# A change to a kernel

A Trainium2 kernel in raw Bass for eight cores. Each change is traced through the code before it is run; then its result is given, and at the end why.

## The inputs

From the reference program:

~~~python
kernel_name = 'mk_recurrent_d2_jaxref_1024_7e9f06'
~~~

The reference program's inputs, by name, type and shape, before any split over the cores:

~~~text
L0_attn_x: float32 [8, 4096, 1024]
L0_attn_a_param: float32 [1024]
L0_attn_w_in: float32 [8, 128, 128]
L0_attn_b_in: float32 [8, 128]
L0_attn_w_a: float32 [8, 128, 128]
L0_attn_b_a: float32 [8, 128]
L0_ffn_W1: float32 [4096, 1024]
L0_ffn_b1: float32 [4096]
L0_ffn_W2: float32 [1024, 4096]
L0_ffn_b2: float32 [1024]
L1_attn_ln_gamma: float32 [1024]
L1_attn_ln_beta: float32 [1024]
L1_attn_W_in: float32 [1024, 4232]
L1_attn_b_in: float32 [4232]
L1_attn_A_log: float32 [8]
L1_attn_D_skip: float32 [8]
L1_attn_dt_bias: float32 [8]
L1_attn_W_out: float32 [2048, 1024]
L1_attn_b_out: float32 [1024]
L1_ffn_w_gate: int32 [3072, 1024]
L1_ffn_w_up: int32 [3072, 1024]
L1_ffn_w_down: int32 [1024, 3072]
~~~

## The kernel

This version passes the check below. Parts that the changes do not touch are left out, as marked.

~~~python
import numpy as np
import concourse.bass as bass
import concourse.mybir as mybir
from concourse.bass_utils import run_bass_kernel_spmd
F32 = mybir.dt.float32
BF16 = mybir.dt.bfloat16
I32 = mybir.dt.int32
AF = mybir.ActivationFunctionType
ALU = mybir.AluOpType
AX = mybir.AxisListType
T = 4096
D = 1024
NB = 8
NC = 32
KEEP = 11264 + 192
# ... lines 16 to 33 left out
    def do(self, f, *toks, tok=True):
        self.items.append((f, self.due([t for t in toks if t is not None]), tok))
        if tok:
            self.n += 1
            return (self.sem, self.n)
        return None
# ... lines 40 to 59 left out
class Prog:
    def __init__(self, nc):
# ... lines 62 to 64 left out
        self.PE = Queue(self.sem("s_pe"), False)
        self.DVE = Queue(self.sem("s_dve"), True)
        self.ACT = Queue(self.sem("s_act"), True)
        self.POOL = Queue(self.sem("s_pool"), False)
        self.SP = Queue(self.sem("s_sp"), False)
    def sem(self, name):
        return self.nc.alloc_semaphore(name)
    def slot(self, name):
        s = Slot(self.sem("d_" + name))
        self.slots.append(s)
        return s
    def dma(self, q, slot, out, in_, *toks):
        slot.n += 1
        sem = slot.sem
        q.do(lambda e: e.dma_start(out=out, in_=in_).then_inc(sem, 16), *toks, tok=False)
        return (sem, 16 * slot.n)
    def all_done(self):
        out = [q.last() for q in (self.PE, self.DVE, self.ACT, self.POOL)]
        return [t for t in out + [s.tok() for s in self.slots] if t is not None]
    def fence(self, queues=None):
        toks = self.all_done()
        for q in queues or (self.PE, self.DVE, self.ACT, self.POOL, self.SP):
# ... lines 87 to 89 left out
        self.nc, self.at, self.end = nc, at, end
    def get(self, name, shape, dt):
        size = int(np.prod(shape[1:])) * (2 if dt == BF16 else 4)
        at = (self.at + 31) // 32 * 32
        assert at + size <= self.end, f"{name}: {at + size - self.end} bytes too many"
        self.at = at + size
        return self.nc.alloc_sbuf_tensor_at(name, shape, dt, offset=at)
def build():
    nc = bass.Bass("TRN2", target_bir_lowering=False)
    P = Prog(nc)
    PE, DVE, ACT, POOL, SP = P.PE, P.DVE, P.ACT, P.POOL, P.SP
# ... lines 101 to 118 left out
    h1_d = dmid("h1", [2 * NB, 128, 32, 256], BF16)
    gt_d = dmid("gt", [NB, 8, 128, 2, 512], F32)
    x1_d = dmid("x1", [T, D], F32)
    x1T_d = dmid("x1t", [NB, 128, 8, 512], F32)
    st_d = dmid("st", [NB, 12, 128], F32)
    xn_d = dmid("xn1", [NB, 128, 8, 512], BF16)
    z_d = dmid("zs", [NC, 128, 16, 128], BF16)
    xs_d = dmid("xs", [NC, 128, 2048], BF16)
# ... lines 127 to 133 left out
    WB = base + KEEP
    X0 = WB + 32 * 4096
    N0 = X0 + 24 * 1024 + 32
    T0 = N0 + 16 * 1024
    S0 = T0 + 8 * 1024
    G0 = S0 + 16 * 1024
    def at(name, shape, dt, offset):
        return nc.alloc_sbuf_tensor_at(name, shape, dt, offset=offset)
    raw = [at(f"raw{k}", [128, 1024], F32, WB + 4096 * k) for k in range(32)]
    WW = at("WW", [128, 32, 2048], BF16, WB)
    WWf = at("WWf", [128, 32, 1024], F32, WB)
    Lh = [at(f"Lh{k}", [128, 1024], BF16, WB + 4096 * k) for k in range(32)]
    Hh = [at(f"Hh{k}", [128, 1024], BF16, WB + 4096 * k + 2048) for k in range(32)]
    psum = [nc.alloc_psum_tensor(f"ps{i}", [128, 512], F32) for i in range(8)]
# ... lines 148 to 154 left out
    bz, dsk, cst, a_par = cons[:, 64:81], cons[:, 81:89], cons[:, 89:93], cons[:, 93:101]
# ... lines 156 to 176 left out
    xt = [at(f"xt{i}", [128, 1024], F32, X0 + 4096 * i) for i in range(6)]
    xnT = [at(f"xnT{i}", [128, 8, 512], BF16, N0 + 8192 * i) for i in range(2)]
    thx = [at(f"thx{i}", [128, 2, 512], F32, T0 + 4096 * i) for i in range(2)]
    thx0 = [at(f"thx0_{i}", [128, 2, 512], F32, o) for i, o in enumerate((
        X0 + 16384, X0 + 20480, N0 + 8192, N0 + 12288, btok_at, ws_at))] + thx
# ... lines 182 to 192 left out
    s_c = P.slot("const")
    s_x = [P.slot(f"x{i}") for i in range(6)]
    s_w1 = [P.slot(f"w1_{i}") for i in range(32)]
    xtok = {}
    xfree = [None] * 6
    def a_load(n):
        if n < NC:
            i = n % 6
            xtok[n] = P.dma(SP, s_x[i], xt[i][:], x[n * 128:(n + 1) * 128, :], xfree[i])
    w1_tok = []
    for n in range(4):
        a_load(n)
# ... lines 205 to 209 left out
    s_gw = P.slot("gw")
    t_gw = P.dma(POOL, s_gw, gw.rearrange("p h j -> p (h j)"), gw_d)
    t = POOL.do(lambda g: g.memset(idf[:], 1.0))
    t_id = POOL.do(lambda g: g.affine_select(
        idf[:], idf[:], pattern=[[1, 128]], base=0, channel_multiplier=-1,
        compare_op=ALU.is_equal, fill=0.0), t)
    POOL.do(lambda g: g.memset(onesf[:], 1.0))
    POOL.do(lambda g: g.memset(mhalf[:], -0.5))
    t = POOL.do(lambda g: g.memset(tri[:], 1.0))
    t = POOL.do(lambda g: g.affine_select(
        tri[:], tri[:], pattern=[[1, 128]], base=0, channel_multiplier=-1,
        compare_op=ALU.is_ge, fill=0.0), t)
    t_const = POOL.do(lambda g: g.tensor_copy(idb[:], idf[:]), t_id)
# ... lines 223 to 227 left out
    def w1_sum(k):
# ... lines 229 to 233 left out
        else:
            t = DVE.do(lambda v: v.tensor_reduce(acc[:, k:k + 1], raw[k][:], axis=AX.X, op=ALU.add,
                                                 apply_absolute_value=True), w1_tok[k])
        t_abs.append(t)
    def w_total(a0, a1, toks):
        return DVE.do(lambda v: v.tensor_reduce(acc[:, 33:34], acc[:, a0:a1], axis=AX.X, op=ALU.add), *toks)
# ... lines 240 to 253 left out
    def w1_tern(k, c0, n, H, *toks):
        src = raw[k][:, c0:c0 + n]
        t = ACT.do(lambda s: s.activation(H, src, AF.Sign, bias=thr[:, 0:1]), *toks)
# ... lines 257 to 262 left out
    s_gt = [P.slot(f"gt{i}") for i in range(8)]
# ... lines 264 to 266 left out
    def a_stat(b, tt):
        n = b * 4 + tt
        i = n % 6
        for hf in range(2):
            t = DVE.do(lambda v, hf=hf: v.bn_stats(
                bst[:, tt, hf, :], xt[i][:, hf * 512:(hf + 1) * 512]), xtok[n])
        return DVE.do(lambda v: v.bn_aggr(mv[:, tt, :], bst[:, tt].rearrange("p a c -> p (a c)")), t)
    def a_rstd(t):
        t = DVE.do(lambda v: v.tensor_scalar_add(ve[:], mv[:, :, 1], EPS), t)
        return POOL.do(lambda g: g.tensor_tensor(rs[:], ve[:], mhalf[:, 0:4], op=ALU.pow), t, t_const)
    def a_apply(b, t_rs):
        for tt in range(4):
            n = b * 4 + tt
            i = n % 6
            lnx[n] = DVE.do(lambda v, tt=tt, i=i: v.tensor_scalar(
                xt[i][:], xt[i][:], mv[:, tt, 0:1], rs[:, tt:tt + 1],
                op0=ALU.subtract, op1=ALU.mult), t_rs)
    def a_trans(b, k):
        bk = 3 + k % 3
        for tt in range(4):
            n = b * 4 + tt
            t = PE.do(lambda e, tt=tt, n=n: e.transpose(
                psum[bk][:, tt * 128:(tt + 1) * 128], xt[n % 6][:, k * 128:(k + 1) * 128], idf[:]),
                pf[bk], lnx[n], t_const)
            if k == 7:
                xfree[n % 6] = t
        tr_evac[(b, k)] = ACT.do(lambda s: s.activation(xnT[b % 2][:, k, :], psum[bk][:], AF.Copy),
                                 t, xnT_free[b % 2], *(xn1_free if b == 1 else ()))
    def a_gates(b, k):
        j = k % 2
        G, fr = (thx[j], thx_free[j]) if b else (thx0[k], None)
        bk = 3 + k % 3
        for gi in (1, 0):
            gate_tok[gi] = PE.do(lambda e, gi=gi: e.matmul(
                psum[6 + gi][:], gw[:, gi * 8 + k, :], xnT[b % 2][:, k, :], start=True, stop=True),
                t_gw, tr_evac[(b, k)], pf[6 + gi])
        th = {}
        for gi in (1, 0):
            th[gi] = pf[6 + gi] = ACT.do(lambda s, gi=gi: s.activation(
                G[:, 1 - gi, :], psum[6 + gi][:], AF.Tanh, scale=0.5,
                bias=bcol[:, 8 * gi + k:8 * gi + k + 1]), gate_tok[gi], fr, t_par)
        t1 = DVE.do(lambda v: v.tensor_scalar(G[:, 0, :], G[:, 0, :],
                                              par[:, 40 + k:41 + k], 1.0, op0=ALU.max, op1=ALU.add), th[1], t_par)
        t2 = pf[bk] = DVE.do(lambda v: v.scalar_tensor_tensor(
            G[:, 1, :], G[:, 1, :], 1.0, psum[bk][:], op0=ALU.add, op1=ALU.mult), th[0])
        if b:
            thx_free[j] = gt_tok[(b, k)] = P.dma(POOL, s_gt[j], gt_d[b, k], G[:], t1, t2)
        else:
            gt0[k] = (t1, t2)
# ... lines 316 to 318 left out
    s_h = [P.slot(f"h{i}") for i in range(3)]
    t_w1 = {}
    def a_ffn(b, ft):
        n = b * 32 + ft
        i = n % 3 if b < NB - 1 else ft % 8
        for dc in range(8):
            w = (t_w1h[(ft // 4, dc)] if ft < 8 else t_w1[(ft // 8, dc)], tr_evac[(b, dc)]) + ((pf[i],) if dc == 0 else ())
            t = PE.do(lambda e, dc=dc: e.matmul(
                psum[i][:], Lh[(ft // 8) * 8 + dc][:, (ft % 8) * 128:(ft % 8 + 1) * 128], xnT[b % 2][:, dc, :],
                start=(dc == 0), stop=(dc == 7)), *w, tok=(dc == 7))
        j = (n // 2) % 3
        pf[i] = ACT.do(lambda s: s.activation(
            hst[j][:, :, ft % 2, :], psum[i].rearrange("p (c t) -> p c t", t=256), AF.Gelu,
            bias=b1s[:, ft:ft + 1]), t, hst_free[j])
        if ft % 2:
            f0 = ft - 1
            hst_free[j] = P.dma(SP, s_h[j], h1_d[b * 2:(b + 1) * 2, :, f0:f0 + 2, :].rearrange("c p f t -> p c (f t)"),
                                hst[j].rearrange("p c f t -> p c (f t)"), pf[i])
        if ft == 31:
            xnT_free[b % 2] = t
            h1st[b] = list(hst_free)
        if b == NB - 1 and ft in (7, 15):
            h1_free[ft // 8] = t
    s_w2 = [P.slot(f"w2{i}") for i in range(2)]
# ... lines 343 to 347 left out
    def a_w2load(n):
        if n < 64:
            f = n % 32
            w2_tok[n] = P.dma(POOL, s_w2[n % 2], wst[n % 2][:], W2T[f * 128:(f + 1) * 128, :], *w2free[n % 2])
    def a_w2():
# ... lines 353 to 355 left out
        if n == 32 and w2["thr"] is None:
            w2["thr"] = w_threshold(2, 7, w2["sum"])
# ... lines 358 to 362 left out
        if n < 32:
            t = DVE.do(lambda v: v.tensor_reduce(
                acc[:, f:f + 1], wst[i][:], axis=AX.X, op=ALU.add, apply_absolute_value=True), td)
            w2free[i] = (t,)
            t_w2a.append(t)
            if n == 31:
                w2["sum"] = w_total(0, 32, t_w2a)
# ... lines 370 to 380 left out
    t = ACT.do(lambda s: s.activation(pc(1), pc(1), AF.Ln, bias=1.0), t)
# ... lines 382 to 392 left out
    for k in range(2, 32):
# ... lines 394 to 398 left out
        if k == 7:
            a_apply(0, t_rs)
            a_trans(0, 0)
        if k > 7 and k % 3 == 2:
            j = (k - 8) // 3
            if j < 7:
                a_trans(0, j + 1)
            a_gates(0, j)
    hst_free = list(junk_free)
    for k in range(8):
        gt_tok[(0, k)] = P.dma(POOL, s_gt[(k + 2) % 8], gt_d[0, k], thx0[k][:], *gt0[k], w1_tok[31])
# ... lines 410 to 412 left out
    for n in range(4, 8):
        a_load(n)
# ... lines 415 to 428 left out
    sv = [at("sv0", [128, 8, 512], F32, X0), at("sv1", [128, 8, 512], F32, S0)]
    gv = [at(f"gv{i}", [128, 512], F32, X0 + 16384 + 2048 * i) for i in range(2)]
    cl = [at("cl0", [128, 514], F32, X0 + 20480), at("cl1", [128, 514], F32, G0 + 2176)]
    rd = at("rd", [128, 512], F32, X0 + 22560)
    h1s = [WW[:, 8 * i:8 * i + 8, 0:1024] for i in range(2)]
    xr = [at(f"xr{i}", [128, 512], F32, T0 + 2048 * i) for i in range(3)]
    rd3 = at("rd3", [128, 512], F32, T0 + 6144)
    mG = Mem(nc, G0, END)
    wtl = mG.get("wtl", [128, 8, 136], BF16)
    gv += [at(f"gv{i}", [128, 512], F32, WB + 4096 * (26 + i)) for i in (2, 3)]
    rdl = [rd] + [at(f"rd{i}", [128, 512], F32, WB + 4096 * (29 + i)) for i in (1, 2)] + [rd3]
    s_gv = [P.slot(f"gv{i}") for i in range(4)]
    s_sv = [[P.slot(f"sv{i}_{j}") for j in range(2)] for i in range(2)]
# ... lines 442 to 444 left out
    rec_tok, scar_tok = {}, {}
# ... lines 446 to 452 left out
    def b_gvload(n):
        if n < NB * 8:
            i = gvi(n)
            gv_tok[n] = P.dma(SP, s_gv[i], gv[i][:], gt_d[n // 8, n % 8, :, 0, :], *gv_free[i], gt_tok[divmod(n, 8)])
    def b_svload(n):
        if n < NB * 8:
# ... lines 459 to 464 left out
    def b_recI(n):
        if n < NB * 8:
            ci_tok[n] = POOL.do(lambda g: g.tensor_copy(cl[n % 2][:, 0:2], car[:, n % 8, :]),
                                *cl_free[n % 2], car_tok[n % 8])
    def b_recA(n):
# ... lines 470 to 475 left out
        car_tok[k] = POOL.do(lambda g: g.tensor_copy(car[:, k, :], L[:, 512:514]), tc)
# ... lines 477 to 480 left out
    def b_recM(n):
        G = gv[gvi(n)]
        ta, tr = rex[n]
        ta = ACT.do(lambda s: s.activation(G[:], G[:], AF.Ln, scale=-0.25, bias=zq[:, 1:2]), ta, t_q)
        ta = ACT.do(lambda s: s.activation(G[:], G[:], AF.Exp, scale=0.5), ta)
        rex[n] = (ta, tr)
    def b_recC(n):
        b, k = divmod(n, 8)
        G, r, i = gv[gvi(n)], rdl[rdi(n)], rdi(n)
        S = sv[b % 2][:, k, :]
# ... lines 491 to 495 left out
        rec_tok[n] = rd_free[i] = DVE.do(lambda v: v.tensor_tensor_scan(
            S, r[:], S, init, op0=ALU.mult, op1=ALU.add), tm, tr, scar_tok.get(n - 8))
        scar_tok[n] = POOL.do(lambda g: g.tensor_copy(scar[:, k:k + 1], S[:, 511:512]), rec_tok[n],
                              gt_tok[(0, 5)])
    s_h1 = [P.slot(f"h1l{i}") for i in range(2)]
    h1_tok = {}
    s_xr = [P.slot(f"xr{i}") for i in range(3)]
    s_xo = [P.slot(f"xo{i}") for i in range(3)]
# ... lines 504 to 506 left out
    def b_load(n):
        if n < 2 * NB:
            h1_tok[n] = P.dma(SP, s_h1[n % 2], h1s[n % 2], h1_d[n].rearrange("p (a f) t -> p a (f t)", a=8),
                              h1_free[n % 2], *h1st[n // 2])
# ... lines 511 to 513 left out
    def b_early(q):
        if q == 0:
            free = tuple(xfree)
            gv_free[0] = gv_free[1] = sv_free[0][0] = sv_free[0][1] = free
            rd_free[0] = xfree[(NB * 4 - 1) % 6]
            cl_free[0] = free
            cl_free[1] = (gate_tok[0],)
            rd_free[3] = thx_free[1]
            xr_free[0] = xr_free[1] = thx_free[0]
            xr_free[2] = thx_free[1]
            b_recI(0)
            b_recI(1)
            for n in (0, 1):
                b_gvload(n)
                b_svload(n)
        if q in (1, 4, 7, 10):
            k = 2 * (q // 3)
            for step in (b_recA, b_recM, b_recC):
                step(k)
                step(k + 1)
            b_recI(k + 2)
            b_recI(k + 3)
            if k < 6:
# ... lines 537 to 544 stand in the diff
            b_load(1)
    for b in range(NB):
        nxt = b + 1 < NB
        for q in range(16):
            if b == 0 and q < 12:
                w1_next(8 + 2 * q)
                w1_next(9 + 2 * q)
            if b == 0 and q == 15:
                w2free = [tuple(sgn_free), tuple(sgn_free)]
# ... lines 554 to 560 stand in the diff
                if q - late == 2:
# ... lines 562 to 573 stand in the diff
                b_early(q)
            a_ffn(b, 2 * q)
            a_ffn(b, 2 * q + 1)
    assert w2["n"] == 64
    endA = (PE.last(), DVE.last())
    sv_free[1] = [tuple(hst_free) + w2free[0] + w2free[1] + (lt_free[0],)] * 2
    gv_free[2] = gv_free[3] = endA
    rd_free[1] = rd_free[2] = endA[0]
    def winp(dc, c0, n):
        if c0 >= 4096:
            return wtl[:, dc, c0 - 4096:c0 - 4096 + n]
        q, c = divmod(c0, 1024)
        if q == 2:
            return wn[dc][:, c:c + n]
        return Lh[(24 + dc if dc < 4 else 8 + dc, dc, 0, 16 + dc)[q]][:, c:c + n]
    wn = [at(f"wn{i}", [128, 1024], BF16, N0 + 2048 * i) for i in range(8)]
    s_wr = [P.slot("winx"), P.slot("winz")]
    win_todo = [(dc, q) for q in (4, 3, 2) for dc in range(8)] + [(dc, 0) for dc in range(4)]
    win_todo += [(dc, 1) for dc in range(8)] + [(dc, 0) for dc in range(4, 8)]
    def b_winload(*toks):
# ... lines 594 to 596 left out
        win["t"] = P.dma(POOL, s_wr[q < 2], winp(dc, c0, n), Win[dc * 128:(dc + 1) * 128, c0:c0 + n], *endA, *toks)
# ... lines 598 to 600 left out
    def b_down(g):
# ... lines 602 to 604 left out
        for e in range(2):
            fb = 2 * p + e
            for f in range(32):
                t = PE.do(lambda q, f=f, fb=fb, e=e: q.matmul(
                    psum[bk][:, e * 256:(e + 1) * 256], Hh[f][:, fb * 128:(fb + 1) * 128], H[:, f // 4, f % 4, :],
# ... lines 610 to 614 left out
    def b_silu(g):
        p = g % 4
        bk = g % 6
        for e in range(2):
            sl = slice(e * 256, (e + 1) * 256)
            pf[bk] = ACT.do(lambda s, e=e, sl=sl: s.activation(
                psum[bk][:, sl], psum[bk][:, sl], AF.Silu, bias=b2c[:, 2 * p + e:2 * p + e + 1]), dn_tok[g])
    def b_tail(g):
        hb, p = divmod(g, 4)
        b, half = divmod(hb, 2)
        bk = g % 6
        S = sv[b % 2][:, 2 * p:2 * p + 2, half * 256:(half + 1) * 256]
        n = b * 8 + 2 * p
        tm = pf[bk] = DVE.do(lambda v: v.tensor_mul(S, S, psum[bk].rearrange("p (e t) -> p e t", e=2)),
                             pf[bk], rec_tok[n], rec_tok[n + 1], scar_tok[n], scar_tok[n + 1])
        X = xr[g % 3].rearrange("p (e t) -> p e t", e=2)
        ta = DVE.do(lambda v: v.tensor_add(X, X, S), tm, xr_tok[g])
        if half and p % 2:
            sv_free[b % 2][p // 2] = (ta,)
        xr_free[g % 3] = xo_tok[g] = P.dma(POOL, s_xo[g % 3], x1T_d[b, :, 2 * p:2 * p + 2, half * 256:(half + 1) * 256],
                                           X, ta)
# ... lines 636 to 645 stand in the diff
    mG = Mem(nc, G0 + 2176, END)
    R = [mG.get(f"R{i}", [128, 128], F32) for i in range(3)]
    Bw = mG.get("Bw", [128, 8, 64], BF16)
    sst = at("sst", [128, 4, 8, 6], F32, sst_at)
    srow = at("srow", [12, 128], F32, di_at)
    smv = at("smv", [128, 4, 2], F32, sst_at + 768)
    ssm = at("ssm", [128, 2, 4], F32, sst_at + 800)
    st12 = at("st12", [128, 3, 4], F32, sst_at + 832)
    def uTk(b, k):
        if b % 2 == 0:
            return uT0[:, k, :]
        return Lh[8 + k // 2][:, (k % 2) * 512:(k % 2) * 512 + 512]
    lnq = [("s", b, k, 5 + (b * 8 + k) % 4) for b in range(2) for k in range(8)]
    lnq += [("a", 0, k, k % 4) for k in range(8)]
    for b in range(NB):
        if b + 2 < NB:
            lnq += [("s", b + 2, k) for k in range(8)]
        if b + 1 < NB:
            lnq += [("a", b + 1, k) for k in range(8)]
# ... lines 665 to 678 stand in the diff
    def c_load():
        j = xq_n[0]
        if j >= len(lnq):
            return
        xq_n[0] += 1
        _, b, k, i = lnq[j]
        xq_tok[j] = P.dma(POOL, s_xq[i], xq[i][:], x1T_d[b, :, k, :], *xq_free[i],
                          *(xo_tok[b * 8 + h * 4 + k // 2] for h in range(2)))
    def c_stat():
        j = xq_n[1]
        xq_n[1] += 1
        kind, b, k, i = lnq[j]
        assert kind == "s"
        bk = 6 + k % 2
        for c in range(4):
            t = PE.do(lambda e, c=c: e.transpose(psum[bk][:, c * 128:(c + 1) * 128],
                                                 xq[i][:, c * 128:(c + 1) * 128], idf[:]),
                      xq_tok[j], pf[bk], tok=(c == 3))
# ... lines 697 to 700 left out
        xq_free[i] = (P.dma(POOL, s_xw[i], x1_d[b * 512:(b + 1) * 512, k * 128:(k + 1) * 128].rearrange(
            "(c p) f -> p c f", p=128), xq[i].rearrange("p (c f) -> p c f", f=128), t),)
        x1_tok[b] = x1_tok.get(b, ()) + xq_free[i]
    def c_rowa(b):
# ... lines 705 to 707 left out
        sl = slice(b * 4, (b + 1) * 4)
        t0 = DVE.do(lambda v: v.tensor_copy(st12[:, 0, :], smv[:, :, 0]), t)
        DVE.do(lambda v: v.tensor_copy(mu_all[:, sl], smv[:, :, 0]))
        DVE.do(lambda v: v.tensor_scalar_add(ssm[:, 0, :], smv[:, :, 1], EPS))
        t = DVE.do(lambda v: v.tensor_scalar(ssm[:, 1, :], smv[:, :, 1], 1.0 + EPS, EPS * EPS,
                                             op0=ALU.mult, op1=ALU.add))
        t = POOL.do(lambda g: g.tensor_tensor(st12[:, 1:3, :].rearrange("p a c -> p (a c)"),
                                              ssm.rearrange("p a c -> p (a c)"), mhalf[:], op=ALU.pow), t)
        return t0, t
    def c_rowb(b, t0, t):
        sl = slice(b * 4, (b + 1) * 4)
        DVE.do(lambda v: v.tensor_copy(r_all[:, sl], st12[:, 1, :]), t)
        t = PE.do(lambda e: e.transpose(psum[7][0:12, 0:128], st12.rearrange("p a c -> p (a c)"), idf[:]),
                  t, t0, pf[7])
        t = pf[7] = DVE.do(lambda v: v.tensor_copy(srow[:], psum[7][0:12, 0:128]), t, st_tok.get(b - 1),
                           gt_tok[(0, 5)])
        st_tok[b] = P.dma(POOL, s_row[0], st_d[b], srow[:], t)
    def c_rowl(b):
        row_tok[b] = P.dma(POOL, s_row[1], rows.rearrange("p a t -> p (a t)"),
                           bass.AP(st_d.tensor, b * 1536, [[0, 128], [1, 1536]]), st_tok[b], *row_free[0])
    def c_app():
        j = xq_n[1]
        xq_n[1] += 1
# ... lines 731 to 747 stand in the diff
    b_svload(9)
    s_bx = P.slot("bx")
    for n in (8, 9):
        b_recA(n)
    for n in (8, 9):
        b_recM(n)
    b_recI(10)
    b_recI(11)
    for i in range(NC):
        m = 2 * i + 8
        last = i - (NC - 4)
        if i:
            b_silu(2 * i - 2)
            b_silu(2 * i - 1)
        if m + 2 < NB * 8:
            b_recA(m + 2)
            b_recA(m + 3)
            b_recM(m + 2)
# ... lines 766 to 768 left out
        if i % 2 == 0 and i > 1:
            b_load(i // 2 + 1)
# ... lines 771 to 773 left out
        if m < NB * 8:
            b_recC(m)
            b_recC(m + 1)
            for n in (m + 4, m + 5):
                b_gvload(n)
            for n in (m + 2, m + 3):
                b_svload(n)
        if i:
            b_xload(2 * i + 1)
            b_xload(2 * i + 2)
        if last == 0:
            free = sv_free[0][0] + sv_free[0][1] + (rec_tok[NB * 8 - 1],)
            xq_free[0:4] = [free] * 4
            row_free[0] = xb_free[0] = xb_free[1] = uT_free[0] = free
            c_rowl(0)
            for _ in range(4):
                c_load()
            t_bx = P.dma(SP, s_bx, WWf[:, 28:32, 0:512], bass.AP(binx.tensor, 0, [[0, 128], [512, 4], [1, 512]]),
                         rec_tok[NB * 8 - 1])
# ... lines 793 to 806 stand in the diff
                c_load()
        b_down(2 * i + 1)
        if last < 0 and len(win_todo) > 16:
            t = b_winload()
            if len(win_todo) == 16:
                t_winx = t
        elif i >= 26 and len(win_todo) > 12:
            b_winload(*(xq_free[5] + xq_free[6] + xq_free[7] + xq_free[8]))
        if last >= 2:
            for _ in range(4):
                b_winload(dn_tok[2 * (NC - 2) - 1])
    for e in range(2):
        b_silu(2 * NC - 2 + e)
    for e in range(2):
        b_tail(2 * NC - 2 + e)
    while win_todo:
# ... lines 823 to 830 stand in the diff
        tiles = (Hh, Lh)[half]
        return tiles[3 * dc + c // 1024][:, c % 1024:c % 1024 + 128]
    gu_todo = [(half, dc, i) for half in range(2) for dc in range(8) for i in range(4)]
    s_gu = [P.slot("gu0"), P.slot("gu1")]
    t_gu = [None, None]
    def gu_load(*toks):
        half, dc, i = gu_todo.pop(0)
        src, c0, n, tile, d0 = ((wgT, 0, 1024, 0, 0), (wgT, 1024, 512, 1, 0),
                                (wuT, 0, 512, 1, 512), (wuT, 512, 1024, 2, 0))[i]
        t_gu[half] = P.dma(POOL, s_gu[half], (Hh, Lh)[half][3 * dc + tile][:, d0:d0 + n],
                           src[dc * 128:(dc + 1) * 128, half * 1536 + c0:half * 1536 + c0 + n], *toks)
    mbn = [0]
    def c_bank():
# ... lines 844 to 853 stand in the diff
        i = c_bank()
        for dc in range(8):
            t = PE.do(lambda e, dc=dc: e.matmul(psum[i][0:8, :], winp(dc, 4224, 8), uTk(b, dc),
                                                start=(dc == 0), stop=(dc == 7)),
                      uT_tok[b], pf[i], t_winx, tok=(dc == 7))
        t = pf[i] = DVE.do(lambda v: v.tensor_copy(dts, psum[i][0:8, :]), t, *dts_free[0])
        dt_tok[b] = P.dma(SP, s_dt, dt_d[b * 4:(b + 1) * 4].rearrange("c h t -> h c t"),
                          dts.rearrange("h (c t) -> h c t", t=128), t)
        dts_free[0] = (dt_tok[b],)
        i2 = c_bank()
        for dc in range(8):
            t = PE.do(lambda e, dc=dc: e.matmul(psum[i2][:], winp(dc, 4096, 128), uTk(b, dc),
# ... lines 866 to 872 stand in the diff
    def c_btok(b):
        for tt in range(4):
            c = b * 4 + tt
            t = PE.do(lambda e, tt=tt, c=c: e.transpose(psbt[:, tt * 64:(tt + 1) * 64],
                                                        Bf[:, c * 128:(c + 1) * 128], idb[0:64, 0:64]),
                      bc_tok[b], pf[5], tok=(tt == 3))
        pf[5] = btk_tok[b] = DVE.do(lambda v: v.tensor_copy(
# ... lines 880 to 886 stand in the diff
                      pf[i], t_win, tok=(dc == 7))
        pe_t = t
        pf[i] = ACT.do(lambda s: s.activation(
            zst[j][:, :, ft % 2, :], psum[i].rearrange("p (c t) -> p c t", t=128), AF.Silu,
            bias=bz[:, ft:ft + 1]), t, *z_free[j])
        if ft % 2:
# ... lines 893 to 902 stand in the diff
            t = PE.do(lambda e, dc=dc: e.matmul(psum[i][:], uTk(b, dc)[:, tt * 128:(tt + 1) * 128],
# ... lines 904 to 915 stand in the diff
        c0 = g * 16
        sl = P.slot(f"mid{g}")
        t = P.dma(SP, sl, R[0][:], dt_d[c0:c0 + 16].rearrange("c h t -> (c h) t"),
                  *[dt_tok[b] for b in range(g * 4, g * 4 + 4)], *R_free[0])
        yield
        t = DVE.do(lambda v: v.tensor_scalar_add(R[0][:], R[0][:], cst[:, 0:1]), t, t_bdt)
        t1 = ACT.do(lambda s: s.activation(R[1][:], R[0][:], AF.Abs), t)
        t1 = ACT.do(lambda s: s.activation(R[1][:], R[1][:], AF.Exp, scale=-1.0), t1)
        t1 = ACT.do(lambda s: s.activation(R[1][:], R[1][:], AF.Ln, bias=1.0), t1)
        yield
        t = DVE.do(lambda v: v.scalar_tensor_tensor(R[0][:], R[0][:], 0.0, R[1][:], op0=ALU.max, op1=ALU.add), t1)
        t1 = DVE.do(lambda v: v.tensor_scalar(R[1][:], R[0][:], cst[:, 3:4], None, op0=ALU.mult), t, t_nA)
        zer = bass.AP(zq[:].tensor, 0, [[2, 128], [0, 128]])
        tL = DVE.do(lambda v: v.tensor_tensor_scan(R[2][:], R[1][:], zer, 0.0, op0=ALU.add, op1=ALU.add), t1)
        t_mid[("L", g)] = P.dma(SP, sl, L_d[c0:c0 + 16].rearrange("c h t -> (c h) t"), R[2][:], tL)
        t = DVE.do(lambda v: v.tensor_scalar_max(R[0][:], R[0][:], 1e-18), t)
        yield
        t = ACT.do(lambda s: s.activation(R[0][:], R[0][:], AF.Ln), t)
        tp = DVE.do(lambda v: v.tensor_sub(R[0][:], R[2][:], R[0][:]), t, tL)
        tw = ACT.do(lambda s: s.activation(R[1][:], R[0][:], AF.Exp, scale=-1.0, bias=R[2][:, 127:128]), tp)
# ... lines 936 to 946 left out
        i2 = bank()
        t = PE.do(lambda e: e.matmul(psum[i2][:, 0:128], onesf[0:1, :], drow, start=True, stop=True), t, pf[i2])
        dv = psum[i2][:, 0:128].rearrange("p (c j e) -> p c j e", j=4, e=2)
        DVE.do(lambda v: v.tensor_copy(decS[0:64, c0:c0 + 16, :], dv[0:64, :, :, 0]), t)
        t_mid[g] = pf[i2] = DVE.do(lambda v: v.tensor_copy(decS[64:128, c0:c0 + 16, :], dv[64:128, :, :, 1]))
        R_free[0] = (t_mid[g], t_mid[("L", g)])
        yield
    xg = [at("xg0", [128, 8, 512], BF16, X0), at("xg1", [128, 8, 512], BF16, N0)]
    Lb = [at("Lb0", [128, 8, 128], F32, X0 + 8192), at("Lb1", [128, 8, 128], F32, N0 + 8192)]
    xsc = [at("xsc0", [128, 2048], BF16, X0 + 12288), at("xsc1", [128, 2048], BF16, N0 + 12288)]
    zc = [at("zc0", [128, 16, 128], BF16, X0 + 16384), at("zc1", [128, 16, 128], BF16, T0)]
    yst = [at("yst0", [128, 16, 128], BF16, X0 + 20480), at("yst1", [128, 16, 128], BF16, T0 + 4096)]
    def hi(k):
        return WB + 4096 * k + 2048
    def lo(k):
        return WB + 4096 * k
    Mx = [at(f"Mx{i}", [128, 8, 128], BF16, hi(24 + i)) for i in range(2)]
    Cx = at("Cx", [128, 4, 2, 128], BF16, hi(26))
    sct = at("sct", [128, 8, 128], BF16, hi(27))
    eL = at("eL", [128, 4, 128], F32, hi(28))
    stf = [at(f"stf{i}", [128, 512], F32, hi(29 + i)) for i in range(2)]
# ... lines 968 to 977 stand in the diff
    def d_load(c):
        if c >= NC:
            return
        i = c % 2
        sc_tok[c] = (
            P.dma(SP, s_sc[i][0], Lb[i][:], bass.AP(L_d.tensor, c * 1024, [[0, 128], [1, 1024]]).rearrange(
                "p (h t) -> p h t", t=128), *sc_free[i][0], t_mid[("L", c // 16)]),
            P.dma(SP, s_sc[i][1], xsc[i][:], xs_d[c], *sc_free[i][1], *xs_tok[c]),
            P.dma(SP, s_sc[i][2], zc[i][:], z_d[c], *sc_free[i][2], *z_tok[c // 4]))
    mx_tok, mx_free = {}, [None, None]
    el_tok, el_free = {}, [None]
    cx_free, bw_free, sct_free = [None], [None], [None]
    ready = {}
    def d_decay(c):
        i = c % 2
        g, cc = c // 16, c % 16
        for e in range(2):
            src = Lb[i].rearrange("p (j e) t -> p j e t", e=2)[64 * e:64 * e + 64, :, e, :]
            t = ACT.do(lambda s, e=e, src=src: s.activation(eL[64 * e:64 * e + 64], src, AF.Exp),
                       sc_tok[c][0], el_free[0])
        el_tok[c] = t
        for h in range(8):
            t = DVE.do(lambda v, h=h: v.tensor_scalar(
                Lb[i][:, h, :], Lb[i][:, h, :], LpT[g][:, cc * 8 + h:cc * 8 + h + 1], 80.0,
                op0=ALU.subtract, op1=ALU.min), sc_tok[c][0], t_mid[g], t)
        t = ACT.do(lambda s: s.activation(Mx[i][:], Lb[i][:], AF.Exp), t, mx_free[i])
        mx_tok[c] = t
        sc_free[i][0] = (t,)
    def d_prep(c):
        i = c % 2
        g, cc = c // 16, c % 16
        sl = slice(c * 128, (c + 1) * 128)
        t = PE.do(lambda e: e.matmul(psum[7][:, 0:128], Bf[:, sl], CC[0:64, sl], start=True, stop=True), pf[7])
        t = pf[7] = DVE.do(lambda v: v.tensor_mul(BCm[:], psum[7][:, 0:128], tri[:]), t)
        bcb = bass.AP(BCm[:].tensor, 0, [[128, 128], [0, 8], [1, 128]])
        t = mx_free[i] = DVE.do(lambda v: v.tensor_mul(sct[:], Mx[i][:], bcb), t, mx_tok[c], sct_free[0])
        t1 = DVE.do(lambda v: v.tensor_add(sct[:], sct[:], DI[:]), t)
# ... lines 1015 to 1026 stand in the diff
    yt, y_tok = {}, {}
    def d_ypair(c, j):
        i = c % 2
        bk = 4 + j % 2
        X = xsc[i]
        for hf in range(2):
            PE.do(lambda q, hf=hf: q.matmul(
                psum[bk][:, hf * 256:(hf + 1) * 256], stb[:, j * 256 + hf * 128:j * 256 + (hf + 1) * 128],
                Cx[:, j].rearrange("p e t -> p (e t)"), start=True, stop=False),
                ready[c][1], stb_tok[0], pf[bk], tok=False)
            for e in range(2):
                h = 2 * j + e
                t = PE.do(lambda q, h=h, hf=hf, e=e: q.matmul(
                    psum[bk][:, hf * 256 + e * 128:hf * 256 + (e + 1) * 128],
                    X[:, h * 256 + hf * 128:h * 256 + (hf + 1) * 128], sct[:, h, :], start=False, stop=(e == 1)),
                    ready[c][0], sc_tok[c][1], tok=(e == 1 and hf == 1))
        def by_head(a):
            return a[:, 4 * j:4 * j + 4, :].rearrange("p (e f) t -> p f e t", e=2)
# ... lines 1045 to 1048 left out
        if j == 3:
            cx_free[0] = sct_free[0] = t
            sc_free[i][2] = (pf[bk],)
            y_tok[c] = P.dma(POOL, s_y[i], y_d[c], yst[i][:], pf[bk])
            yst_free[i] = (y_tok[c],)
    def d_state(c, q):
        i = c % 2
        X = xsc[i]
        for j in (2 * q, 2 * q + 1):
            for e in range(2):
                h = 2 * j + e
                t = PE.do(lambda p, h=h, e=e, j=j: p.matmul(
                    psum[6][64 * e:64 * e + 64, (j % 2) * 256:(j % 2 + 1) * 256], Bw[:, h, :],
                    X[:, h * 256:(h + 1) * 256], start=True, stop=True), ready[c][2], sc_tok[c][1], pf[6])
        for j in (2 * q, 2 * q + 1):
            S = stf[q][:, (j % 2) * 256:(j % 2 + 1) * 256]
# ... lines 1065 to 1067 left out
        if q == 1:
            bw_free[0] = t
            sc_free[i][1] = (t,)
            DVE.do(lambda v: v.tensor_copy(stb[:, 0:512], stf[0][:]), pf[6], yt[c])
            stb_tok[0] = DVE.do(lambda v: v.tensor_copy(stb[:, 512:1024], stf[1][:]))
    s_xg = [P.slot(f"xg{i}") for i in range(2)]
    xg_tok, xg_free = {}, [(), ()]
    def g_load(n):
        if n < 2 * NB:
            b = n % NB
            xg_tok[n] = P.dma(SP, s_xg[n % 2], xg[n % 2].rearrange("p k t -> p (k t)"),
                              xn_d[b].rearrange("p k t -> p (k t)"), *xg_free[n % 2], *xn_tok[b])
    for b in range(NB):
        c_small(b)
        for q in range(32):
            if q % 2 == 0 and (b + 2 < NB if q < 16 else b + 1 < NB):
                if q < 16:
                    c_stat()
                else:
                    c_app()
                c_load()
# ... lines 1089 to 1099 stand in the diff
                c_xs(b, q // 4, q % 4)
            else:
                c_z(b, q - 16)
            if q == 1:
# ... lines 1104 to 1110 stand in the diff
                    d_load(0)
                    g_load(0)
                if q == 4:
                    for h in range(8):
                        t_di = DVE.do(lambda v, h=h: v.tensor_scalar_mul(DI[:, h, :], idf[:], dsk[:, h:h + 1]),
                                      t_const, st_tok[NB - 1])
                if q == 8:
# ... lines 1118 to 1123 stand in the diff
                next(mid)
# ... lines 1125 to 1130 stand in the diff
    s_wo = P.slot("wo")
    wd = Hh[0:24]
    wo = [Lh[k] for k in (28, 29, 30, 31)]
    wo.append(at("wo_g", [128, 1024], BF16, G0))
    wo.append(at("wo_x", [128, 1024], BF16, X0 + 6144))
    wo += [Hh[24], Hh[25]] + [Lh[k] for k in range(8)]
    wd_todo = list(range(24))
    wo_todo = list(range(16))
    hgs_free = [()] * 3
    sg_free = [None, None]
    s_hg = [P.slot(f"hg{i}") for i in range(3)]
    hg_tok = {}
    gcnt = [0]
    def g_ft(p, b, ft):
        n = p * NB + b
        X = xg[n % 2]
        i = gcnt[0] % 2
        j = (gcnt[0] // 2) % 3
        gcnt[0] += 1
        for dc in range(8):
            t = PE.do(lambda e, dc=dc: e.matmul(psum[i][:], gu(p, 0, dc, ft), X[:, dc, :],
# ... lines 1152 to 1155 left out
        for dc in range(8):
            t = PE.do(lambda e, dc=dc: e.matmul(psum[2 + i][:], gu(p, 1, dc, ft), X[:, dc, :],
                                                start=(dc == 0), stop=(dc == 7)), pf[2 + i], tok=(dc == 7))
        pf[2 + i] = sg_free[i] = DVE.do(lambda v: v.tensor_mul(
            hgs[j][:, :, ft % 2, :], sg[i].rearrange("p (c t) -> p c t", t=128),
            psum[2 + i].rearrange("p (c t) -> p c t", t=128)), t, ts, *hgs_free[j])
        if ft % 2:
            f0 = p * 12 + ft - 1
            t2 = P.dma(POOL, s_hg[j], hg_d[b * 4:(b + 1) * 4, :, f0:f0 + 2, :].rearrange("c p f t -> p c (f t)"),
                       hgs[j].rearrange("p c f t -> p c (f t)"), pf[2 + i])
            hgs_free[j] = (t2,)
        if ft == 11:
            xg_free[n % 2] = (t,)
            hg_tok[n] = hgs_free[0] + hgs_free[1] + hgs_free[2]
    hl = [at(f"hl{i}", [128, 24, 128], BF16, o) for i, o in enumerate((X0, X0 + 8192, N0 + 8192))]
    yl = [at(f"yl{i}", [128, 16, 128], BF16, o) for i, o in enumerate((X0 + 16384, X0 + 20480, T0))]
    xl = [at(f"xl{i}", [128, 1024], F32, o) for i, o in enumerate((S0, S0 + 4096, T0 + 4096))]
# ... lines 1173 to 1175 left out
    s_e = [[P.slot(f"e{i}_{j}") for j in range(4)] for i in range(3)]
# ... lines 1177 to 1180 left out
    def e_loadh(n):
        e_tok[(1, n)] = P.dma(SP, s_e[n % 3][1], hl[n % 3][:], hg_d[n], *e_free[n % 3][1],
                              *hg_tok[n // 4], *hg_tok[NB + n // 4])
# ... lines 1184 to 1186 left out
    def wo_load(*toks):
        f = wo_todo.pop(0)
        wot["t"] = P.dma(POOL, s_wo, wo[f][:], Wo[f * 128:(f + 1) * 128, :], *toks)
    wot = {}
    d_load(1)
    for n in range(2 * NB):
        p, b = n // NB, n % NB
        g_load(n + 1)
        if n == 2 * NB - 1:
            e_free[0][1] = xg_free[0]
            e_loadh(0)
        for q in range(2):
# ... lines 1199 to 1226 left out
            elif NB <= n < NB + 4:
                for _ in range(3):
                    fd = wd_todo.pop(0)
                    t_wd = P.dma(POOL, s_wd, wd[fd][:], wdT[fd * 128:(fd + 1) * 128, :], *endP)
            if c == NC - 2:
# ... lines 1232 to 1238 left out
                s_bo = P.slot("bo")
# ... lines 1240 to 1243 left out
                wo_load(mx_free[0])
        if n == NB - 1:
# ... lines 1246 to 1262 left out
    def e_down(n, hf):
# ... lines 1264 to 1266 left out
        sl = slice(hf * 512, (hf + 1) * 512)
        for f in range(24):
            td = PE.do(lambda e, f=f: e.matmul(psum[bd][:], hl[i][:, f, :], wd[f][:, sl],
# ... lines 1270 to 1274 left out
    def e_out(n, hf):
# ... lines 1276 to 1278 left out
        sl = slice(hf * 512, (hf + 1) * 512)
        for f in range(16):
            to = PE.do(lambda e, f=f: e.matmul(psum[bo_][:], yl[i][:, f, :], wo[f][:, sl],
# ... lines 1282 to 1286 left out
        X = xl[i][:, sl]
        t = DVE.do(lambda v: v.tensor_scalar(sx[k][:], X, mu_all[:, n:n + 1], r_all[:, n:n + 1],
                                             op0=ALU.subtract, op1=ALU.mult), e_tok[(2, n)], *sx_free[k])
        t = DVE.do(lambda v: v.tensor_add(sx[k][:], sx[k][:], bo[:, sl]), t, t_bo)
# ... lines 1291 to 1295 left out
        t = DVE.do(lambda v: v.tensor_add(X, X, sx[k][:]), t)
        sx_free[k] = (t,)
        if n == NC - 1:
            P.dma(SP, P.slot(f"last{hf}"), out[n * 128:(n + 1) * 128, sl], X, t)
        elif hf:
            t = P.dma(POOL, s_e[i][3], out[n * 128:(n + 1) * 128, :], xl[i][:], t)
# ... lines 1302 to 1312 left out
    with nc.Block() as block:
        @block.gpsimd
        def _(e):
            POOL.play(e)
# ... lines 1317 to 1361 left out
~~~

## The check

Each version is built for the chip and then run in the instruction-level simulator with its race detector on. The run must end, and the outputs must be finite and agree with the reference within bounds. A version can fail by a data race, a semaphore race, a deadlock, NaN or inf, wrong values, a read of memory that it has not written, or a refusal by the build. The simulator fills memory that was never written with NaN and refuses most reads of bytes that still belong to an earlier tile.

## Change 1, to the kernel above

~~~diff
--- before.py
+++ after.py
@@ -537,8 +537,9 @@
                 for n in (k + 2, k + 3):
                     b_gvload(n)
                     b_svload(n)
+        if q == 8:
+            b_load(0)
         if q == 11:
-            b_load(0)
             for g in range(3):
                 b_xload(g)
         if q == 14:
@@ -554,7 +555,7 @@
                 a_w2load(0)
                 a_w2load(1)
             if nxt:
-                late = 3 if b == 0 else 0
+                late = 2 if b == 0 else 0
                 if q - late in (1, 2):
                     a_stat(b + 1, 2 * (q - late) - 2)
                     t_st = a_stat(b + 1, 2 * (q - late) - 1)
@@ -562,12 +563,15 @@
                     t_rs = a_rstd(t_st)
                 if q - late == 4:
                     a_apply(b + 1, t_rs)
-                if 7 <= q - late // 2 <= 14:
-                    a_gates(b + 1, q - late // 2 - 7)
-                if 6 <= q - late // 2 <= 13:
-                    a_trans(b + 1, q - late // 2 - 6)
-                if q in (3, 5, 14, 15):
-                    a_load((b + 2) * 4 + (3, 5, 14, 15).index(q))
+                if b == 1 and q == 0:
+                    a_gates(1, 7)
+                if 7 <= q - late <= 14:
+                    a_gates(b + 1, q - late - 7)
+                if 6 <= q - late <= 13:
+                    a_trans(b + 1, q - late - 6)
+                for i, ql in enumerate((3, 5, 14 if b else 15, 15)):
+                    if q == ql:
+                        a_load((b + 2) * 4 + i)
             if b >= 1 and q % 4 != 2:
                 a_w2()
             if not nxt:
@@ -636,10 +640,12 @@
     xq = [at(f"xq{i}", [128, 512], F32, o) for i, o in enumerate(
         (X0, X0 + 2048, X0 + 4096, X0 + 6144, T0 + 6144, *(WB + 4096 * k for k in range(24, 28))))]
     rows = at("rows", [128, 3, 512], F32, X0 + 8192)
-    xb = [at(f"xb{i}", [128, 512], BF16, X0 + 14336 + 1024 * i) for i in range(2)]
+    xb = [at(f"xb{i}", [128, 512], BF16, o) for i, o in enumerate(
+        (X0 + 14336, X0 + 15360, WB + 4096 * 29 + 2048, WB + 4096 * 29 + 3072))]
     uT0 = at("uT0", [128, 8, 512], BF16, X0 + 16384)
-    zst = [at(f"zst{i}", [128, 4, 2, 128], BF16, T0 + 2048 * i) for i in range(2)]
-    xst = [at(f"xst{i}", [128, 512], BF16, T0 + 4096 + 1024 * i) for i in range(2)]
+    zst = [at(f"zst{i}", [128, 4, 2, 128], BF16, o) for i, o in enumerate((T0, T0 + 2048, WB + 4096 * 25 + 2048))]
+    xst = [at(f"xst{i}", [128, 512], BF16, o) for i, o in enumerate(
+        (WB + 4096 * 31 + 2048, WB + 4096 * 31 + 3072, T0 + 4096, T0 + 5120))]
     dts = at("dts", [128, 512], F32, S0)[64:72, :]
     Bf = at("Bf", [64, T], BF16, S0)
     CC = at("CC", [128, T], BF16, S0 + 8192)
@@ -665,14 +671,14 @@
     lnq = [e if len(e) == 4 else e + ((n - 24) % 5,) for n, e in enumerate(lnq)]
     s_xq = [P.slot(f"xq{i}") for i in range(9)]
     s_xw = [P.slot(f"xw{i}") for i in range(9)]
-    s_xb = [P.slot(f"xb{i}") for i in range(2)]
+    s_xb = [P.slot(f"xb{i}") for i in range(4)]
     s_row = [P.slot("row0"), P.slot("row1")]
     xq_free = [()] * 9
     xq_tok = {}
     xq_n = [0, 0]
     x1_tok, xn_tok, row_tok, st_tok = {}, {}, {}, {}
     row_free, st_prev = [()], [None]
-    xb_free = [(), ()]
+    xb_free = [()] * 4
     sst_tok = {}
     uT_tok = {}
     uT_free = [(), ()]
@@ -731,17 +737,17 @@
         kind, b, k, i = lnq[j]
         assert kind == "a"
         X, U = xq[i], uTk(b, k)
+        i2 = k % 4 if b else k % 2
         t = DVE.do(lambda v: v.tensor_sub(X[:], X[:], rows[:, 0, :]), xq_tok[j], row_tok[b])
-        tx = DVE.do(lambda v: v.tensor_mul(xb[k % 2][:], X[:], rows[:, 1, :]), t, *xb_free[k % 2])
+        tx = DVE.do(lambda v: v.tensor_mul(xb[i2][:], X[:], rows[:, 1, :]), t, *xb_free[i2])
         tu = DVE.do(lambda v: v.tensor_mul(U, X[:], rows[:, 2, :]), *uT_free[b % 2])
         xq_free[i] = (tu,)
         if k == 7:
             row_free[0] = (tu,)
         uT_tok[b] = ACT.do(lambda s: s.activation(U, U, AF.Identity, scale=gam[:, k:k + 1], bias=bet[:, k:k + 1]), tu)
-        t = P.dma(POOL, s_xb[k % 2], xn_d[b, :, k, :], xb[k % 2][:], tx)
-        xb_free[k % 2] = (t,)
-        if k > 5:
-            xn_tok[b] = xb_free[0] + xb_free[1]
+        xb_free[i2] = (P.dma(POOL, s_xb[i2], xn_d[b, :, k, :], xb[i2][:], tx),)
+        if k == 7:
+            xn_tok[b] = sum(xb_free, ())
     for n in range(8, 12):
         b_gvload(n)
     b_svload(8)
@@ -793,14 +799,14 @@
         if 6 <= i < 9:
             c_load()
         b_down(2 * i)
+        if i in (18, 26):
+            c_rowb((i - 18) // 8, *ln_t)
         if i in (17, 25):
             ln_t = c_rowa((i - 17) // 8)
         if 9 <= i < 25:
             c_stat()
             if i < 22:
                 c_load()
-        if i in (18, 26):
-            c_rowb((i - 18) // 8, *ln_t)
         if last > 0:
             for _ in range((3, 3, 2)[last - 1]):
                 c_app()
@@ -823,8 +829,9 @@
         b_winload(PE.last())
     t_win = win["t"]
     endB = (PE.last(), DVE.last(), ACT.last()) + tuple(xr_free)
-    xq_free[4] = endB
-    uT_free[1] = endB
+    endBc = endB[:3]
+    xq_free[4] = (rec_tok[NB * 8 - 1],)
+    uT_free[1] = xb_free[2] = xb_free[3] = endBc
     c_rowl(1)
     def gu(half, which, dc, ft):
         c = which * 1536 + ft * 128
@@ -844,10 +851,10 @@
         i = mbn[0] % 5
         mbn[0] += 1
         return i
-    s_z = [P.slot(f"z{i}") for i in range(2)]
-    xst_free = [endB, endB]
-    s_xs = [P.slot(f"xs{i}") for i in range(2)]
-    dts_free = [endB]
+    s_z = [P.slot(f"z{i}") for i in range(3)]
+    xst_free = [endBc, endBc, endB, endB]
+    s_xs = [P.slot(f"xs{i}") for i in range(4)]
+    dts_free = [endBc]
     s_dt = P.slot("dt")
     dt_tok, bc_tok, btk_tok, z_tok, xs_tok = {}, {}, {}, {}, {}
     def c_small(b):
@@ -866,7 +873,7 @@
                                                 start=(dc == 0), stop=(dc == 7)),
                       pf[i2], tok=(dc == 7))
         sl = slice(b * 512, (b + 1) * 512)
-        ACT.do(lambda s: s.activation(Bf[:, sl], psum[i2][0:64, :], AF.Identity, bias=bz[0:64, 16:17]), t, *endB)
+        ACT.do(lambda s: s.activation(Bf[:, sl], psum[i2][0:64, :], AF.Identity, bias=bz[0:64, 16:17]), t, *endBc)
         ACT.do(lambda s: s.activation(CC[0:64, sl], psum[i2][64:128, :], AF.Identity, bias=bz[64:128, 16:17]))
         bc_tok[b] = pf[i2] = ACT.do(lambda s: s.activation(CC[64:128, sl], psum[i2][64:128, :], AF.Identity,
                                                            bias=bz[64:128, 16:17]))
@@ -880,7 +887,7 @@
             Btok[:, b * 4:(b + 1) * 4, :].rearrange("p c n -> p (c n)"), psbt[:, 0:256]), t)
     def c_z(b, ft):
         i = c_bank()
-        j = (ft // 2) % 2
+        j = (ft // 2 + 8 * b) % 3
         for dc in range(8):
             t = PE.do(lambda e, dc=dc: e.matmul(psum[i][:], winp(dc, ft * 128, 128), uTk(b, dc),
                                                 start=(dc == 0), stop=(dc == 7)),
@@ -893,10 +900,10 @@
             t = P.dma(SP, s_z[j], z_d[b * 4:(b + 1) * 4, :, ft - 1:ft + 1, :].rearrange("c p f t -> p c (f t)"),
                       zst[j].rearrange("p c f t -> p c (f t)"), pf[i])
             z_free[j] = (t,)
-            z_tok[b] = z_free[0] + z_free[1]
+            z_tok[b] = sum(z_free, ())
         if ft == 15:
             uT_free[b % 2] = (pe_t,)
-    z_free = [endB, endB]
+    z_free = [endB] * 3
     def c_xs(b, tt, fb):
         i = c_bank()
         for dc in range(8):
@@ -904,12 +911,12 @@
                                                 winp(dc, 2048 + fb * 512, 512),
                                                 start=(dc == 0), stop=(dc == 7)),
                       pf[i], tok=(dc == 7))
-        j = fb % 2
+        j = fb
         pf[i] = DVE.do(lambda v: v.tensor_add(xst[j][:], psum[i][:], WWf[:, 28 + fb, 0:512]),
                        t, *xst_free[j], t_bx)
         t = P.dma(SP, s_xs[j], xs_d[b * 4 + tt, :, fb * 512:(fb + 1) * 512], xst[j][:], pf[i])
         xst_free[j] = (t,)
-        xs_tok[b * 4 + tt] = (xst_free[0] + xst_free[1])
+        xs_tok[b * 4 + tt] = sum(xst_free, ())
     t_mid = {}
     R_free = [endB]
     def c_mid(g, bank):
@@ -968,10 +975,7 @@
     stb = at("stb", [128, 1024], BF16, hi(31))
     sg = [at(f"sg{i}", [128, 512], BF16, lo(24) + 1024 * i) for i in range(2)]
     hgs = [at(f"hgs{i}", [128, 4, 2, 128], BF16, lo(25 + i)) for i in range(3)]
-    DVE.do(lambda v: v.memset(stf[0][:], 0.0), endB[0])
-    DVE.do(lambda v: v.memset(stf[1][:], 0.0))
-    DVE.do(lambda v: v.memset(Cx[:], 0.0))
-    t_st0 = DVE.do(lambda v: v.memset(stb[:], 0.0))
+    t_cx0 = DVE.do(lambda v: v.memset(Cx[:], 0.0), endB[0])
     s_sc = [[P.slot(f"sc{i}_{j}") for j in range(3)] for i in range(2)]
     sc_tok = {}
     sc_free = [[()] * 3 for _ in range(2)]
@@ -1015,12 +1019,12 @@
         for e in range(2):
             ccb = bass.AP(CC[:].tensor, 64 * e * T + c * 128, [[T, 64], [0, 4], [1, 128]])
             t2 = el_free[0] = DVE.do(lambda v, e=e, ccb=ccb: v.tensor_mul(
-                Cx[64 * e:64 * e + 64, :, e, :], eL[64 * e:64 * e + 64], ccb), el_tok[c], cx_free[0], t_st0)
+                Cx[64 * e:64 * e + 64, :, e, :], eL[64 * e:64 * e + 64], ccb), el_tok[c], cx_free[0], t_cx0)
         btb = bass.AP(Btok[:].tensor, c * 64, [[NC * 64, 128], [0, 8], [1, 64]])
         wtb = bass.AP(wsT[g][:].tensor, cc * 8, [[128, 128], [1, 8], [0, 64]])
         t3 = DVE.do(lambda v: v.tensor_mul(Bw[:], btb, wtb), bw_free[0], btk_tok[c // 4])
         ready[c] = (t1, t2, t3)
-    stb_tok = [t_st0]
+    stb_tok = [None]
     st_free = [None]
     yst_free = [(), ()]
     s_y = [P.slot(f"y{i}") for i in range(2)]
@@ -1089,11 +1093,11 @@
             if b + 2 < NB:
                 if q == 18:
                     ln_t = c_rowa(b + 2)
-                if q == 22:
+                if q == 27:
                     c_rowb(b + 2, *ln_t)
                 if q == 31:
                     c_rowl(b + 2)
-            if b < 2 and q % 2 == 0 or b == 0 and q < 16:
+            if 0 < b < NB - 1 and q % 5 == 3:
                 if gu_todo and gu_todo[0][0] == 0:
                     gu_load(endB[0])
             if q < 16:
@@ -1104,7 +1108,7 @@
                 c_btok(b)
             if b == NB - 1:
                 if q == 0:
-                    free = row_free[0] + xb_free[0] + xb_free[1] + uT_free[0]
+                    free = row_free[0] + sum(xb_free, ()) + uT_free[0]
                     xg_free[0] = free
                     sc_free[0] = [free] * 3
                     yst_free[0] = free
@@ -1118,6 +1122,10 @@
                     d_decay(0)
                 if q == 16:
                     d_prep(0)
+                if q == 24:
+                    DVE.do(lambda v: v.memset(stf[0][:], 0.0), *xb_free[2], *xb_free[3])
+                    DVE.do(lambda v: v.memset(stf[1][:], 0.0))
+                    stb_tok[0] = DVE.do(lambda v: v.memset(stb[:], 0.0), *xst_free[0], *xst_free[1])
             if b == 4 and q % 5 == 2 and q < 30:
                 if q == 2:
                     mid = c_mid(0, c_bank)
@@ -1125,6 +1133,7 @@
     assert gu_todo[0][0] == 1
     endC = (PE.last(), DVE.last(), ACT.last()) + z_tok[NB - 1] + xs_tok[NC - 1]
     xg_free[1] = (PE.last(),)
+    mx_free[1] = z_free[2][0]
     sc_free[1] = [endC] * 3
     yst_free[1] = endC
     s_wd = P.slot("wd")
~~~

### Trace

1. Hunks in order.
- `b_load(0)` moves from q 11 to q 8.
- Block 0 uses `late = 2`. `a_gates(1, 7)` moves to b 1, q 0, and the third `a_load` of block 0 moves to q 15.
- `xb` grows to 4 (new at hi(29)), `zst` to 3 (new at hi(25)), and `xst` to 4 (new at hi(31)). The `s_xb`, `s_z` and `s_xs` slots follow.
- `c_app` indexes `i2`.
- `c_rowb` goes ahead of `c_rowa`/`c_stat` in the NC loop, and from q 22 to q 27 later.
- `endBc` drops `xr_free`; `xq_free[4]` becomes the last `rec_tok`.
- The `stf`/`stb` memsets move to b 7, q 24; the Cx memset stays.
- `gu_load` is rescheduled. `mx_free[1]` is set after the loop.

2. `b_load(0)` at q 8 writes `h1s[0]`, that is lo(0..7). Could PE still be reading Lh[0..7]? At b 7, ft 0 to 7 read `Lh[0..7]`, and `if b == NB - 1 and ft in (7, 15)` stores `h1_free[0]` at q 3. `b_early(8)` runs later, so the token exists and is waited on. `h1st[0]` dates from b 0. SP is not blocked by anything issued later. Closed.

3. Phase A, b 0: stat at q 3 and 4, rstd q 4, apply q 6. Transposes k 0..7 fall at q 8..15, and gates k 0..6 at q 9..15. Gate 7 is at b 1, q 0, so all eight are covered. For b 1 and up, transposes are at q 6..13 and gates at q 7..14, as before.

4. Does bank 4 survive until the delayed gate? `a_trans(1,7)` uses `3 + 7 % 3` = 4. Between them `a_ffn(0,30)` and `a_ffn(0,31)` use `n % 3`, banks 0..2. The next transpose into bank 4 is `a_trans(2,1)`, which waits on `pf[4]`, by then the gate's t2. `xnT[1]` is read in PE order ahead of `a_ffn(1,31)`, whose token frees it. Closed.

5. `a_load` for b 0: n 8 and 9 go to slots 2 and 3, held by block 0. n 10 and 11 take slots 4 and 5, held by n 4 and 5, whose `xfree` is set by `a_trans(1,7)` at q 15. The loop stands after `a_trans`, so both loads take the new tokens. For b 1 the transpose ends at q 13 and the load is at q 14. The stats at q 3 and 4 wait for loads 4..7, which do not depend on later DVE work. Closed.

6. `xb[2]`, `xb[3]` occupy hi(29), 2 x 1024 bytes, the bytes of Hh[29] and later `stf[0]`. Block 0 of `c_app` runs while the down projection still reads Hh[29]. `i2 = k % 4 if b else k % 2` keeps it on 0 and 1. Block 1 starts at b 0, q 16, and waits `xb_free[2]` = `endBc`, which contains `PE.last()`. Closed.

7. `xn_tok[b]` at k 7 sums four frees: k 4..7 for b of 1 or more, k 6 and 7 for b 0. Each earlier DMA of a slot was awaited before that buffer was rewritten, so the last token of each slot covers all. Each slot has its own semaphore, as the Trainium skill's DMA page asks (one per in-flight slot).

8. `xst[0..1]` fill hi(31), 2048 bytes, shared with Hh[31] and later `stb`. Their `endBc` covers PE. `xst[2..3]` at T0+4096 overlap `xr[2]`, and these have `endB`, which keeps `xr_free`. With j = fb, after fb 3 the sum holds the four DMAs of that tt. `t_bx` data is at lo(28..31), so disjoint.

9. `zst[2]` at hi(25) is 4*2*128*2 = 2048 bytes. The first write waits `endB`, so Hh[25] reads are over. Pairs number 8b + ft//2, mod 3: b 0 gives 0,1,2,0,1,2,0,1, and the three frees at ft 15 cover every slot. For b 7, pairs 56..63 end with 62 in slot 2. `Mx[1]` has the same bytes; does `d_decay(1)` wait? `mx_free[1] = z_free[2][0]` is that DMA's token, and `d_decay` passes `mx_free[i]`. Only `d_decay(0)`, on hi(24), is printed before. Closed.

10. `endBc` elsewhere: `dts`, Bf and CC lie in S0..S0+16 KiB, formerly `sv[1]`. Its last readers are DVE tails, which wait `scar_tok` too; `xr` lies in T0. `uT_free[1]`: Lh[8..11] were h1 data read by PE. `xq[4]` at T0+6144 overlays `rd3`; `xr[2]` ends at T0+6144. The final scan is the last reader of the rd buffers in DVE order, and `rec_tok[63]` marks it. Closed.

11. Moved memsets. `stf[0]` at b 7, q 24 waits `xb_free[2..3]`, whose block-7 uses ended at b 6, q 30. `stf[1]` at hi(30) follows the Cx memset on DVE, which waited `endB[0]`. `stb` waits `xst_free[0..1]`; `c_xs` ran at q < 16. Is `stb_tok[0] = None` ever consumed? `d_ypair` reads it when called, and of the `d_` functions the printed loop calls only `d_load(0)`, `d_decay(0)` and `d_prep(0)` before; the later calls are in left-out lines after the loop. `d_prep` needs only `t_cx0`.

12. `c_rowb(0)` at i 18 uses `ln_t` of i 17, and bank 7 with `pf[7]` from block 0, k 7. The `c_stat` of i 18 (k 1, bank 7) then waits the new `pf[7]`. `c_rowb(1)` at i 26 uses i 25. `c_rowl(0)` at i 28 finds `st_tok[0]`. At q 27, `c_stat` is confined to q < 16 and the mid banks are 0..4, so bank 7 is quiet; `c_rowl` at q 31 follows both it and the q 30 `row_free`. Closed.

13. `gu_load`: b 1..6, q 3,8,13,18,23,28 gives 36 chances for 32 half-0 loads. `assert gu_todo[0][0] == 1` holds. Targets are Hh[0..23], clear of hi(24..31), with `endB[0]` awaited.

14. Every fresh overlap has a token. The riskiest is `zst[2]` against `Mx[1]`, closed by `mx_free[1] = z_free[2][0]`; next is `stf[0]` over `xb[2..3]`, closed by `*xb_free[2], *xb_free[3]`. What remains open is only left-out code, such as a surviving `t_st0`. The forecast is a pass.

Verdict before the run: it passes the check (chance of passing: 87 in 100).

### Result

The version passed the check. It also gave the right result on a Trainium2 chip.

## Why change 1 passed

A near version failed with a data race:

~~~text
RaceCondition: Single-core race (core 0)
WRITE(xt4_164) without proper synchronization with prior op READ(xt4_164) which is PE instruction #310, but this WRITE is only synchronized with PE instructions through #307. The current op is SDMA packets on HWDGE queue of SP (qSPDynamicHW) engines 0,1,2,3,4,5,6,7,8,9,10,11,12,13,14,15 (#57 on engine 0).
Prior Instruction I-4405 :  PE Matmult out=[dt.float32@ps3_set:[[512, 128], [1, 128]]] in=[dt.float32@idf_141_set:[[128, 128], [1, 128]], dt.float32@xt4_164_set+768:[[1024, 128], [1, 128]]] start_tensor_calc=True stop_tensor_calc=True is_transpose=True tile_size=(128, 128) tile_position=(0, 0)  update:S[s_pe]++1
[cut]
~~~

From that version to this one:

~~~diff
--- before.py
+++ after.py
@@ -570,6 +570,7 @@
                 if 6 <= q - late <= 13:
                     a_trans(b + 1, q - late - 6)
-                if q in (3, 5, 14, 15):
-                    a_load((b + 2) * 4 + (3, 5, 14, 15).index(q))
+                for i, ql in enumerate((3, 5, 14 if b else 15, 15)):
+                    if q == ql:
+                        a_load((b + 2) * 4 + i)
             if b >= 1 and q % 4 != 2:
                 a_w2()
~~~

The tightest place is the refill of `xt[4]` during block 0. `a_load(10)` goes to slot 10 % 6 = 4, which still holds token tile 4. `a_trans(1, k)` reads that tile, and only the k = 7 call records `xfree[n % 6] = t`. With `late = 2`, k = q - 8, so k = 7 runs at q 15. The tuple `(3, 5, 14 if b else 15, 15)` puts this load at q 15, and the loop stands after `a_trans`, so the DMA carries the k = 7 token.

The near version loads at q 14. There `a_trans(1, 6)` has just been issued and `xfree[4]` does not yet hold the token of `a_trans(1, 7)`, which runs at q 15. The message names this: the SP write to `xt4_164` against PE #310, a transpose into `ps3` (3 + 6 % 3 = 3) reading `xt4_164` at +768, column 6 × 128. The k = 7 reads would have come later still.

Before the change, `q - late // 2 - 6` with `late = 3` gave k = 7 at q 14, so the load at q 14 was ordered.

The deciding rule, from the code: a load waits on the token `xfree` holds when `a_load` is called.

The trace in hindsight. Step 5 decided it: n 10 and 11 in slots 4 and 5, `xfree` set by `a_trans(1,7)` at q 15, loads issued after it. The near run shows exactly that place breaking one step earlier. Step 14 ranked `zst[2]` against `Mx[1]` as riskiest; the lines do close it, though the near run points to step 5.

Recounts hold: 36 chances for 32 `gu_load` calls, pair 62 in slot 2, `c_rowl(0)` at i 28. Step 10's last use of `rd3` rests partly on left-out lines. The pass settles in the simulator the doubts about `t_st0` and `stb_tok[0] = None`; the chip run gave the right result as well.

To carry over. When a schedule shift moves the call that records a buffer's free token, check for every iteration variant, the first block included, that each refill of that buffer is still issued after that call.
